# A change to a kernel

A Trainium2 kernel in raw Bass. Each change is traced through the code before it is run; then its result is given, and at the end why.

## The inputs

From the reference program:

~~~python
kernel_name = 'mk_gnn_resnorm_d4_gnn_r16_e42ae9'
~~~

The reference program's inputs, by name, type and shape:

~~~text
x: float32 [6250, 128]
src: int32 [100000]
dst: int32 [100000]
edge_attr_4: float32 [100000, 4]
edge_attr_8: float32 [100000, 8]
node_vec1: float32 [6250, 1]
L0_gnn_w_lin1_s: float32 [32, 32]
L0_gnn_w_lin1_v: float32 [32, 32]
L0_gnn_fc_w1: float32 [8, 64]
L0_gnn_fc_w2: float32 [64, 128]
L0_gnn_w_lin2_s: float32 [64, 32]
L0_gnn_w_lin2_v: float32 [64, 32]
L1_gnn_W0: float32 [128, 256]
L1_gnn_b0: float32 [256]
L1_gnn_W1: float32 [256, 256]
L1_gnn_b1: float32 [256]
L1_gnn_W2: float32 [256, 256]
L1_gnn_b2: float32 [256]
L1_gnn_W3: float32 [256, 128]
L1_gnn_b3: float32 [128]
L1_gnn_a0: float32 [1]
L1_gnn_a1: float32 [1]
L1_gnn_a2: float32 [1]
L1_gnn_g0: float32 [256]
L1_gnn_beta0: float32 [256]
L1_gnn_g1: float32 [256]
L1_gnn_beta1: float32 [256]
L1_gnn_g2: float32 [256]
L1_gnn_beta2: float32 [256]
L2_gnn_W_self: float32 [128, 128]
L2_gnn_b_self: float32 [128]
L2_gnn_W_neigh: float32 [128, 128]
L2_gnn_b_neigh: float32 [128]
L3_gnn_W_src: float32 [128, 128]
L3_gnn_W_dst: float32 [128, 128]
L3_gnn_att_src: float32 [2, 64]
L3_gnn_att_dst: float32 [2, 64]
L3_gnn_bias: float32 [128]
L3_gnn_prelu_w: float32 [128]
~~~

## The kernel

This version passes the check below. Parts that the changes do not touch are left out, as marked.

~~~python
import numpy as np
import concourse.bass as bass
from concourse import mybir
from contextlib import ExitStack
F32 = mybir.dt.float32
I32 = mybir.dt.int32
F16 = mybir.dt.float16
U32 = mybir.dt.uint32
ALU = mybir.AluOpType
ACT = mybir.ActivationFunctionType
AX = mybir.AxisListType
P = 128
N = 6250
E = 100000
D = 128
HID = 256
MUL = 32
NT = -(-N // P)
NB = NT + 1
# ... lines 20 to 23 left out
G8 = 8
NG = 104
RING = 4
NCH = NG * G8
assert NCH >= (TC * P + NB * (P - 1)) // P
SCG = TC // G8
REST = TC - SCG * G8
PW = 136
EV, SRC, LO = 128, 131, 132
# ... lines 33 to 37 left out
NEG = -1.0e38
SEGT = 5
NSEG = NB // SEGT
HEADS, CH = 2, 64
# ... lines 42 to 44 left out
        self.sem, self.n = sem, 0
class Steps:
    def __init__(self, eng, count):
        self.eng, self.c, self.turn, self.per, self.k = eng, count, None, 0, 0
    def loop(self, turn, per):
        self.turn, self.per, self.k = turn, per, 0
# ... lines 51 to 53 left out
        self.turn = None
# ... lines 55 to 63 left out
    def wait(self, but=0):
        self.eng.wait_ge(self.c.sem, self.reached() - but)
class Chip:
    def __init__(self, nc, ctx):
        self.nc, self.ctx = nc, ctx
        sb = self.sb
        self.ps = ctx.enter_context(nc.psum_tensor("ps", [P, 8, 512], F32))
        self.ident = sb("ident", [P, P])
        self.ones = sb("ones", [P, P])
        self.upper = sb("upper", [P, P])
# ... lines 74 to 79 stand in the diff
        self.rstd = sb("rstd", [P, NB])
        self.dinv = sb("dinv", [P, NB])
        self.idx = {k: sb(f"index_{k}", [P, NCH], I32) for k in ("dst", "src")}
        self.lo = {k: sb(f"place_{k}", [P, NCH]) for k in ("dst", "src")}
        self.bin_of = {k: sb(f"bin_of_{k}", [1, NCH], I32) for k in ("dst", "src")}
        self.rows = sb("rows", [P, 2, G8, GW])
# ... lines 86 to 88 left out
        sem = self.sem
        self.ready = sem("constants_ready")
        self.held = sem("held")
        self.dve = sem("dve_step")
# ... lines 93 to 95 left out
        self.store = sem("store_done")
# ... lines 97 to 102 left out
    def sb(self, name, shape, dt=F32):
        return self.ctx.enter_context(self.nc.sbuf_tensor(name, shape, dt))
    def sem(self, name):
        return Count(self.ctx.enter_context(self.nc.semaphore(name)))
# ... lines 107 to 109 left out
def tiles(ap, n, width):
    return ap.rearrange("(n p) f -> p n f", p=P)
def setup(c, A, s):
    nc = c.nc
    with nc.Block() as block:
        @block.gpsimd
        def _(pool):
# ... lines 117 to 121 left out
            pool.affine_select(out=c.ident[:, :], in_=c.ident[:, :], compare_op=ALU.not_equal, fill=1.0,
                               base=0, pattern=[[-1, P]], channel_multiplier=1)
            pool.affine_select(out=c.upper[:, :], in_=c.upper[:, :], compare_op=ALU.is_ge, fill=1.0,
                               base=0, pattern=[[-1, P]], channel_multiplier=1)
            pool.iota(c.iota[:, :], pattern=[[1, P]], base=0, channel_multiplier=0,
                      allow_small_or_imprecise_dtypes=True)
# ... lines 128 to 133 stand in the diff
        def _(dve):
            st = Steps(dve, c.dve)
            st(dve.memset(s.key["dst"][:, :], PADKEY))
# ... lines 137 to 149 left out
        def _(sp):
            sp.wait_ge(c.dve.sem, 2)
            for k in ("dst", "src"):
                sp.dma_start(s.key[k][:, 0:TC - 1], A[k + "_main"]).then_inc(s.keys_loaded.sem, 16)
                sp.dma_start(s.key[k][0:TAIL, TC - 1:TC], A[k + "_tail"]).then_inc(s.keys_loaded.sem, 16)
            sp.wait_ge(s.keys_loaded.sem, 64)
# ... lines 156 to 158 left out
    key, binf, lof, pos, base = s.key[k], s.binf, s.lof[k], s.pos[k], s.base[k]
    masks, runs = (s.mask, s.mask2), (s.run, s.run2)
    st = Steps(dve, c.dve)
# ... lines 162 to 190 left out
    half = NCH // 2
    for i, bank in enumerate((banks[3], banks[0])):
# ... lines 193 to 212 left out
    to, each = (s.pos_i, NCH) if k == "dst" else (pos, 1024)
# ... lines 214 to 221 left out
    half = NCH // 2
    for i, bank in enumerate((banks[3], banks[0])):
        last = pe.matmul(c.ps[0:1, bank, 0:half], c.ones[0:NT, 0:1], s.past[0:NT, i * half:(i + 1) * half],
                         start=True, stop=True)
# ... lines 226 to 230 left out
    st = Steps(dve, c.dve)
# ... lines 232 to 238 left out
        def _(dve):
            sort_dve(c, s, dve, "dst", (4, 5, 6, 7))
            fields(c, s, dve, "src", "dst", s.fld[:, :, 4], s.fld[:, :, 5])
        @block.tensor
        def _(pe):
            sort_pe(c, s, pe, (4, 5, 6, 7))
# ... lines 245 to 253 left out
        def _(act):
            width = 2 * G8 * PW
            view = s.dst_rows.rearrange("(p j) w -> p (j w)", p=P)
            src = c.pay[:, :, :, :].rearrange("p h g w -> p (h g w)")
            with act.Fori(0, NG // 2) as i:
                act.dma_start(view[:, bass.ds(i * width, width)], src).then_inc(s.prefilled.sem, 16)
# ... lines 260 to 263 left out
def groups(eng, total, body, ahead=0, per=2):
# ... lines 265 to 277 left out
def after(i, h, by=1, per=2):
# ... lines 279 to 283 left out
def at(q, per, start, n):
    if isinstance(q, int):
        return slice(q * per + start, q * per + start + n)
    return bass.ds(q * per + start, n)
# ... lines 288 to 335 left out
            st(dve.tensor_copy(s.run[:, :], s.key["dst"][:, :])).wait()
            st(dve.scalar_tensor_tensor(s.run[:, :], s.run[:, :], float(PADKEY), s.run[:, :], ALU.is_lt, ALU.mult)).wait()
            st(dve.scalar_tensor_tensor(s.vsrc, s.run[:, :], 256.0, s.lof["src"], ALU.mult, ALU.add)).wait()
# ... lines 339 to 387 left out
        def _(dve):
            st = Steps(dve, c.dve)
            st(dve.tensor_copy(s.kept_place, s.pos["src"]))
            st(dve.tensor_copy(s.kept_value, s.vsrc))
def split_src(c, s, dve):
    st = Steps(dve, c.dve)
# ... lines 394 to 401 left out
    v, st = c.nc.vector, Steps(dve, c.dve)
# ... lines 403 to 406 left out
    st(v.tensor_scalar(c.lo["src"][:, :], s.sum_i, -1.0, None, ALU.add)).wait()
    st(v.scalar_tensor_tensor(c.idx["src"][:, :], s.sums[:, 0, :], 4.0, s.sums[:, 1, :], ALU.mult, ALU.add))
def load_bins(c, eng, k, q):
    _, vals = c.nc.values_load_multi_w_load_instructions(
        c.bin_of[k][0:1, at(q, G8, 0, G8)], engines=[eng], min_val=0, max_val=NB - 1,
        skip_runtime_bounds_check_because="the sort makes them from 0 to NB - 1")
    return vals
# ... lines 414 to 416 left out
def add_chunk(c, dve, q, j, bin_, width, product):
    dve.wait_ge(c.mm.sem, q * G8 + (c.mm.n + j + 1))
    if not (first(q) and j == 0):
        dve.wait_ge(c.added.sem, q * G8 + (c.added.n + j))
    to = c.acc[:, bass.ds(bin_, 1), 0:width]
    c.nc.vector.tensor_tensor(to, to, product, ALU.add).then_inc(c.added.sem, 1)
# ... lines 423 to 470 left out
        def _(pool):
            def ready(q):
                c.hold(pool, c.idx_ready, c.idx_ready.n + q + 1)
                if q >= RING:
                    c.hold(pool, m.prod, m.prod.n + 2 * (q - RING + 1))
            gather(c, pool, "dst", table, lambda q, j: rows_of(q % RING)[:, j, :], ready)
# ... lines 477 to 552 left out
def gather(c, pool, k, table, to, ready, size=G8, per=RING):
    for q in range(NCH // size):
        ready(q)
        for j in range(size):
            t = q * size + j
            pool.indirect_dma_start(to(q, j), None, table,
# ... lines 559 to 564 stand in the diff
    if r < 2:
        return c.rows[:, r, j, 0:used]
# ... lines 567 to 579 stand in the diff
        def _(act):
            def value(q, r, j):
# ... lines 582 to 585 left out
                for i in range(2):
                    last = nc.scalar.activation(s.row_val[:, z, i, :], s.row_hot[:, z, :], ACT.Copy,
                                                scale=s.columns[:, 2 + i, at(q, per, n0 + j, 1)])
                last.then_inc(m.valued.sem, 1)
# ... lines 590 to 595 stand in the diff
                act.wait_ge(m.placed.sem, m.placed.n + NG * per)
                for i in range(2):
                    for b in range(2):
                        last = nc.scalar.activation(s.sums[:, i, b * half:(b + 1) * half],
                                                    c.ps[:, 4 + 2 * i + b, 0:half], ACT.Copy)
                last.then_inc(m.evicted.sem, 1)
        @block.gpsimd
        def _(pool):
            def ready(q):
                if q >= 2 * RING:
                    c.hold(pool, c.mm, c.mm.n + (q - 2 * RING + 1) * half_group)
            to = lambda q, j: row_of(c, s, q // 2 % RING, (q % 2) * half_group + j, used)[:, 0:width]
            gather(c, pool, k, table, to, ready, half_group, 2 * RING)
        @block.vector
        def _(dve):
            if before:
                before(dve)
            def column(q, r, j):
# ... lines 614 to 618 left out
                nc.vector.tensor_scalar(s.row_hot[:, z, :], s.narrow, s.columns[:, 0, at(q, per, n0 + j, 1)], None,
                                        ALU.is_equal).then_inc(m.column.sem, 1)
            def hot(i, r):
                q = RING * i + r
# ... lines 623 to 637 stand in the diff
        def _(pe):
            def place(t, r, opens=False, ends=False):
                pe.wait_ge(m.valued.sem, t + (m.valued.n + 1))
                for i in range(2):
                    for b in range(2):
# ... lines 643 to 650 stand in the diff
                        landed = c.gathered[2 * r + j // half_group]
                        pe.wait_ge(landed.sem, i * (16 * half_group) + (landed.n + 16 * half_group))
                    if not (first(q) and j < ahead):
                        pe.wait_ge(c.added.sem, q * G8 + (c.added.n + j - ahead + 1))
# ... lines 655 to 659 left out
            written_out(NG, product, RING)
# ... lines 661 to 667 stand in the diff
        m.evicted.n += last_
def node_product(c, s, feed, parts, part_width, products, steps, take):
# ... lines 670 to 737 left out
def one(k):
    return slice(k, k + 1) if isinstance(k, int) else bass.ds(k, 1)
def stats(c, s, st, k, ap):
    c.hold(st.eng, st.c, st.reached())
    return c.nc.vector.bn_stats(s.st6[:, one(k), :].rearrange("p a b -> p (a b)"), ap)
def moments(c, s, dve, width):
    v, st = c.nc.vector, Steps(dve, c.dve)
# ... lines 745 to 759 left out
def root(c, s, to, src, bias, width=None):
# ... lines 761 to 764 left out
        def _(act):
            if width:
                act.wait_ge(m.moments.sem, m.moments.n + 1)
            nc.scalar.activation(to, src, ACT.Sqrt, bias=bias).then_inc(m.rooted.sem, 1)
# ... lines 769 to 778 left out
def normalise(c, s, self_term=False, clear=False, table=None, out=None):
# ... lines 780 to 812 left out
def write_table(c, src, table, width):
    nc = c.nc
    with nc.Block() as block:
        @block.sync
        def _(sp):
            for g in range(NSEG):
                sp.dma_start(tiles(table, NB, width)[:, g * SEGT:(g + 1) * SEGT, :], seg(src, g)).then_inc(c.store.sem, 16)
            sp.wait_ge(c.store.sem, c.store.n + 16 * NSEG)
    c.store.n += 16 * NSEG
# ... lines 822 to 825 left out
        def _(dve):
            Steps(dve, c.dve)(nc.vector.memset(c.acc[:, :, :], value))
CUTS = (0, 8, 16, 24, 32, 40, 45, NT)
NCUT = len(CUTS) - 1
ROOT_GUESS = float(0x5f3759df)
def cut_of(k):
    g = max(i for i in range(NCUT) if CUTS[i] <= k)
    return g, k - CUTS[g]
# ... lines 834 to 838 left out
    n, of = CUTS[g + 1] - CUTS[g] - late, CUTS[g] - CUTS[g - 1]
    return range(CUTS[g - 1] + (i - late) * of // n, CUTS[g - 1] + (i - late + 1) * of // n)
def turn_tiles(c, s, pe, of, parts, weights, width, slots, apart=False):
    m = s.m
    def turn(k):
        if k >= 2:
            pe.wait_ge(m.back.sem, m.back.n + k - 1)
        for a in range(parts):
            last = pe.transpose(c.ps[:, k % 2, a * P:(a + 1) * P], of(k)[:, a * P:(a + 1) * P], c.ident[:, :])
        last.then_inc(m.turned.sem, 1)
# ... lines 849 to 867 left out
def cut_moments(c, s, st, g, width, sign=1.0):
# ... lines 869 to 876 left out
    st.wait(but=1)
# ... lines 878 to 881 left out
    guess = s.guess[:, t]
    st(v.tensor_scalar(guess, var.bitcast(I32), 1, None, ALU.arith_shift_right)).wait()
    v.tensor_scalar(c.rstd[:, t].bitcast(I32), guess, -1.0, ROOT_GUESS, ALU.mult, ALU.add).then_inc(s.m.moments.sem, 1)
def cut_root(c, s, st, g):
    t = slice(CUTS[g], CUTS[g + 1])
    st.eng.wait_ge(s.m.moments.sem, s.m.moments.n + g + 1)
    newton(st, c.rstd[:, t], c.mv[:, t, 1], s.newton[:, t]).then_inc(s.m.rooted.sem, 1)
# ... lines 889 to 894 left out
        last = eng.tensor_tensor(y, y, e, ALU.mult)
# ... lines 896 to 901 left out
    node = lambda k: c.acc[:, k, 0:HID]
# ... lines 903 to 906 left out
        def _(pe):
            turn_tiles(c, s, pe, node, parts, s.w[l], HID, slots)
# ... lines 909 to 957 left out
            def measure(k):
                dve.wait_ge(m.taken.sem, m.taken.n + k + 1)
                st(v.bn_stats(s.st6[:, k, :], node(k)))
# ... lines 961 to 985 left out
        def _(pool):
            st = Steps(pool, c.pool)
            for g in range(NCUT):
                cut_root(c, s, st, g)
        @block.sync
        def _(sp):
            for g in range(NCUT):
                sp.wait_ge(m.part.sem, m.part.n + CUTS[g + 1])
                t = slice(CUTS[g], CUTS[g + 1] if g < NCUT - 1 else NB)
                sp.dma_start(tiles(table, NB, HID)[:, t, :], c.acc[:, t, 0:HID]).then_inc(c.store.sem, 16)
            sp.wait_ge(c.store.sem, c.store.n + 16 * NCUT)
# ... lines 997 to 1004 left out
    node = lambda k: c.x[:, k, :]
    with nc.Block() as block:
        @block.tensor
        def _(pe):
            turn_tiles(c, s, pe, lambda k: c.acc[:, k, 0:HID], 2, s.lin2, 2 * MUL, 2, apart=True)
# ... lines 1010 to 1029 left out
            def measure(k):
                dve.wait_ge(m.taken.sem, m.taken.n + k + 1)
                st(v.bn_stats(s.st6[:, k, :], node(k)))
            def rows(g):
                t = slice(CUTS[g], CUTS[g + 1])
                dve.wait_ge(m.part.sem, m.part.n + CUTS[g + 1])
                v.tensor_tensor(c.acc[:, t, 0:D], c.x[:, t, :], spread(c.dinv[:, t], D),
                                ALU.mult).then_inc(m.joined.sem, 1)
# ... lines 1038 to 1080 left out
        def _(sp):
            for g in range(NCUT):
                t = slice(CUTS[g], CUTS[g + 1] if g < NCUT - 1 else NB)
                sp.wait_ge(m.joined.sem, m.joined.n + g + 1)
                sp.dma_start(tiles(table, NB, D)[:, t, :], c.acc[:, t, 0:D]).then_inc(c.store.sem, 16)
            sp.wait_ge(c.store.sem, c.store.n + 16 * NCUT)
# ... lines 1087 to 1092 left out
def residual_glue(c, s, table):
# ... lines 1094 to 1096 left out
    node = lambda k: c.x[:, k, :]
    with nc.Block() as block:
        @block.tensor
        def _(pe):
            turn_tiles(c, s, pe, lambda k: c.acc[:, k, 0:HID], 2, s.w3, D, slots)
# ... lines 1102 to 1121 left out
            def measure(k):
                dve.wait_ge(m.taken.sem, m.taken.n + k + 1)
                st(v.bn_stats(s.st6[:, k, :], node(k)))
# ... lines 1125 to 1145 left out
        def _(pool):
            st = Steps(pool, c.pool)
            for g in range(NCUT):
# ... lines 1149 to 1151 left out
                pool.wait_ge(m.rooted.sem, m.rooted.n + g + 1)
                t = slice(CUTS[g], CUTS[g + 1])
                pool.tensor_tensor(c.mv[:, t, 0], c.mv[:, t, 0], c.rstd[:, t], ALU.mult).then_inc(m.centred.sem, 1)
        @block.sync
        def _(sp):
            for g in range(NCUT):
                sp.wait_ge(m.part.sem, m.part.n + CUTS[g + 1])
                t = slice(CUTS[g], CUTS[g + 1] if g < NCUT - 1 else NB)
                sp.dma_start(tiles(table, NB, D)[:, t, :], c.x[:, t, :]).then_inc(c.store.sem, 16)
            sp.wait_ge(c.store.sem, c.store.n + 16 * NCUT)
    c.store.n += 16 * NCUT
    for x in (m.turned, m.back, m.multiplied, m.taken, m.part):
# ... lines 1164 to 1169 stand in the diff
        st(c.nc.vector.bn_stats(s.st6[:, one(k), :].rearrange("p a b -> p (a b)"),
                                c.x[:, one(k), :].rearrange("p a b -> p (a b)")))
    st.end(NB)
    st.wait()
def add_gat(c, s):
    nc = c.nc
    with nc.Block() as block:
        @block.vector
        def _(dve):
# ... lines 1179 to 1184 left out
            for g in range(0, NSEG, 2):
# ... lines 1186 to 1204 left out
                for k in range(2):
                    x, a, t = one_of(k)
                    st.wait(but=1)
# ... lines 1208 to 1245 stand in the diff
    with nc.Block() as block:
        @block.scalar
        def _(act):
            def masked(i, r, b):
                q = RING * i + r
                if b == 0:
                    act.wait_ge(c.hot_ready.sem, q + (c.hot_ready.n + 1))
                    nc.scalar.activation(s.mask8[:, :, :], hot_of(r), ACT.Copy, scale=-1.0,
                                         bias=1.0).then_inc(m.masked.sem, 1)
# ... lines 1255 to 1274 left out
            def body(i, r):
# ... lines 1276 to 1280 left out
                nc.scalar.activation(heads(s.wt)[:, :, :, CH], s.z[:, :, :], ACT.Exp).then_inc(m.powered.sem, 1)
                if nxt(i, r):
# ... lines 1283 to 1288 stand in the diff
            factor(0, 0)
            written_out(NG, body, RING)
        @block.gpsimd
        def _(pool):
            def ready(q):
                if q >= RING:
                    c.hold(pool, m.weighted, m.weighted.n + q - RING + 1)
            gather(c, pool, "dst", table, lambda q, j: ring_rows(c, q % RING, width)[:, j, :], ready)
        @block.vector
        def _(dve):
            st = Steps(dve, c.dve)
            def hot(i, r):
# ... lines 1301 to 1303 left out
                nc.vector.tensor_tensor(hot_of(r), c.iota[:, :].unsqueeze(1).broadcast_to([P, G8, P]),
                                        c.lo["dst"][:, at(q, G8, 0, G8)].unsqueeze(2).broadcast_to([P, G8, P]),
                                        ALU.is_equal).then_inc(c.hot_ready.sem, 1)
            def chunk_max(i, r, b):
                q = RING * i + r
                dve.wait_ge(m.flipped.sem, q * 4 + (m.flipped.n + b + 1))
                nc.vector.tensor_reduce(s.mx8[:, 2 * b:2 * b + 2, :].rearrange("p j a -> p (j a)"),
                                        c.ps[:, b % 2, :].rearrange("p (k e) -> p k e", e=P),
# ... lines 1312 to 1320 stand in the diff
                top, ou, ad = s.top[:, r % 2, :, :], s.ou[:, :, :, :], s.nt8[:, :, 0:2]
                pen = s.new_bin[:, at(q, G8, 0, G8)]
# ... lines 1323 to 1369 left out
            def body(i, r):
# ... lines 1371 to 1381 left out
                bins = load_bins(c, mybir.EngineType.DVE, "dst", q)
                for j in range(G8):
                    if nxt(i, r) and j < 5:
# ... lines 1385 to 1390 stand in the diff
            for step in range(5):
# ... lines 1392 to 1397 left out
        def _(pe):
# ... lines 1399 to 1427 left out
            def product(i, r):
# ... lines 1429 to 1432 left out
                for j in range(G8):
                    before = j - 3 if j >= 3 else (-2, -1, -3)[j]
                    if not (first(q) and before < 0):
                        pe.wait_ge(c.added.sem, q * 2 * G8 + (c.added.n + 2 * before + 2))
                    pe.matmul(c.ps[:, 5 + j % 3, 0:width], hot_of(r)[:, j, :], s.wt[:, j, :],
                              start=True, stop=True).then_inc(c.mm.sem, 1)
                    if nxt(i, r, 2):
# ... lines 1440 to 1445 stand in the diff
            look_up(0, 0)
            for j in range(G8):
# ... lines 1448 to 1453 stand in the diff
    for x in (m.scaled, m.flipped, m.reduced):
# ... lines 1455 to 1457 left out
def prepare_weights(c, s):
    nc = c.nc
    v = nc.vector
    with nc.Block() as block:
        @block.sync
        def _(sp):
            sp.wait_ge(c.store.sem, c.store.n)
        @block.scalar
        def _(act):
            act.wait_ge(c.load.sem, c.load.n)
            nc.scalar.activation(s.sig[:, :], s.sig[:, :], ACT.Exp, scale=-1.0).then_inc(s.m.rooted.sem, 1)
        @block.vector
        def _(dve):
# ... lines 1471 to 1474 left out
            st(v.tensor_scalar(s.fc2[:, :], s.fc2[:, :], SILU_NORM * 64 ** -0.5, None, ALU.mult))
# ... lines 1476 to 1485 stand in the diff
            for l in range(3):
# ... lines 1487 to 1492 left out
def gnn(nc, A, out, upto=None):
    with ExitStack() as ctx:
        c = Chip(nc, ctx)
        s = Scratch()
        sb = c.sb
        flat = c.acc[:, :, :].rearrange("p n w -> p (n w)")
        at_ = [0]
        def lay(width, dt=F32):
# ... lines 1501 to 1512 left out
        s.fld = sb("fld", [P, TC, 6])
# ... lines 1514 to 1518 left out
        s.base = {k: sb(f"base_{k}", [P, NB]) for k in ("dst", "src")}
# ... lines 1520 to 1524 left out
        s.ex = s.hot_v[:, :, :, :].rearrange("p j a n -> p (j a n)")[:, 0:2 * SEGT * HID].rearrange(
            "p (g n w) -> p g n w", g=2, n=SEGT)
# ... lines 1527 to 1537 left out
        s.ut = sb("ut", [P, 2, 4 * P])
        s.ut4 = s.ut[:, :, :].rearrange("p a n -> p (a n)").rearrange("p (r n) -> p r n", r=4)
        s.ex2 = (s.hot_v[:, :, :, :].rearrange("p j a n -> p (j a n)"),
# ... lines 1541 to 1547 stand in the diff
        s.sums = fld[:, 0:2 * NCH].rearrange("p (k t) -> p k t", k=2)
        s.sum_i, s.sum_h = (fld[:, i * NCH:(i + 1) * NCH].bitcast(I32) for i in (2, 3))
# ... lines 1550 to 1553 left out
        s.col_hot = free[:, 0:4 * NCH // 2].bitcast(F16).rearrange("p (r t) -> p r t", r=4)
        s.row_hot = s.u[:, :, :].rearrange("p a n -> p (a n)")[:, 0:4 * P // 2].bitcast(F16).rearrange(
# ... lines 1556 to 1561 stand in the diff
        s.drop = sb("drop", [P, G8, HEADS])
        s.factor = sb("factor", [P, 2, G8, HEADS])
        s.nt8 = sb("nt8", [P, G8, 2 * HEADS])
# ... lines 1565 to 1567 left out
        s.nt = sb("nt", [P, NB, HEADS])
        s.rcnt = sb("rcnt", [P, NB])
# ... lines 1570 to 1576 stand in the diff
        s.fc2 = sb("fc2", [64, P])
        s.lin2 = sb("lin2", [P, 4 * MUL])
# ... lines 1579 to 1585 left out
        s.wself, s.wneigh = sb("wself", [P, D]), sb("wneigh", [P, D])
        s.bself, s.bneigh = sb("bself", [P, D]), sb("bneigh", [P, D])
        s.wg, s.wdst = sb("wg", [P, D + 4]), sb("wdst", [P, D])
        s.att, s.attw = sb("att", [P, 2, D]), sb("attw", [P, 2, D])
        s.bias, s.prelu = sb("bias", [P, D]), sb("prelu", [P, D])
# ... lines 1591 to 1593 left out
        s.weights = [(s.lin1[0:MUL, 0:MUL], A["L0_gnn_w_lin1_s"]),
# ... lines 1595 to 1600 left out
                     (s.w[0][:, :], A["L1_gnn_W0"]), (halves(s.w[1]), two(A["L1_gnn_W1"])),
                     (halves(s.w[2]), two(A["L1_gnn_W2"])), (halves(s.w3), two(A["L1_gnn_W3"])),
# ... lines 1603 to 1609 stand in the diff
        for i in range(3):
            s.weights += [(s.lin1[MUL + i:P:3, MUL * (i + 1):MUL * (i + 2)], A["L0_gnn_w_lin1_v"]),
                          (s.b[i][:, :], each(A[f"L1_gnn_b{i}"])), (s.gain[i][:, :], each(A[f"L1_gnn_g{i}"])),
                          (s.shift[i][:, :], each(A[f"L1_gnn_beta{i}"])), (s.sig[:, i:i + 1], each(A[f"L1_gnn_a{i}"]))]
        dram = lambda name, shape: nc.dram_tensor(name, shape, F32, kind="Internal").ap()
# ... lines 1615 to 1617 left out
        t4, t5 = dram("table_gcn3", (NB * P, HID)), dram("table_mean", (NB * P, D))
        t6 = dram("table_gat", (NB * P, D + HEADS))
# ... lines 1620 to 1623 left out
        s.turned, s.passed, s.binned = c.sem("ends_turned"), c.sem("ends_passed"), c.sem("chunks_binned")
# ... lines 1625 to 1641 left out
        m.fed = c.sem("tile_fed")
        m.turned = c.sem("tile_turned")
        m.back = c.sem("turned_tile_back")
        m.multiplied = c.sem("tile_multiplied")
        m.taken = c.sem("tile_taken")
        m.rooted = c.sem("root_taken")
# ... lines 1648 to 1653 stand in the diff
        m.joined = c.sem("segment_joined")
# ... lines 1655 to 1657 left out
        m.weighted = c.sem("rows_weighted")
# ... lines 1659 to 1664 stand in the diff
    t0, t1, t2, t3, t4, t5, t6 = tables
    ps, acc, x = c.ps, c.acc, c.x
    v = nc.vector
    def flat(ap):
        return ap.rearrange("p a b -> p (a b)")
    def dump():
        with nc.Block() as block:
            @block.sync
            def _(sp):
                sp.dma_start(tiles(out[0:(NT - 1) * P, :], 0, 0), x[:, 0:NT - 1, :]).then_inc(c.store.sem, 16)
                sp.dma_start(out[(NT - 1) * P:N, :], x[0:LASTN, NT - 1, :]).then_inc(c.store.sem, 16)
                sp.wait_ge(c.store.sem, c.store.n + 32)
# ... lines 1677 to 1689 left out
        def _(dve):
            v.memset(acc[:, :, :], 0.0)
            Steps(dve, c.dve)(v.memset(s.prod[:, :, :], 1.0))
# ... lines 1693 to 1706 left out
    with nc.Block() as block:
        @block.vector
        def _(dve):
# ... lines 1710 to 1745 stand in the diff
_PLAIN = ["x", "L0_gnn_w_lin1_s", "L0_gnn_w_lin1_v", "L0_gnn_fc_w1", "L0_gnn_fc_w2", "L0_gnn_w_lin2_s",
# ... lines 1747 to 1773 left out
~~~

## The check

Each version is built for the chip and then run in the instruction-level simulator with its race detector on. The run must end, and the outputs must be finite and agree with the reference within bounds. A version can fail by a data race, a semaphore race, a deadlock, NaN or inf, wrong values, a read of memory that it has not written, or a refusal by the build. The simulator fills memory that was never written with NaN and refuses most reads of bytes that still belong to an earlier tile. The race detector takes semaphore waits and drains, with what follows from them, as order. Queue order serves between TensorE's matmuls and transposes, except in the row-tile case below; on another engine it does not order a compute instruction's write after an earlier compute instruction's read, whatever the distance. It also counts as data races, when nothing orders them, two engines on one PSUM bank and 32-partition quadrant, reads included; two matmuls from different row tiles of one tiling mode into one bank and quadrant; and two Pool instructions in which different Q7 cores both read or both write the same 16 partitions, the cores being counted from each operand's start partition. A wait on an engine's compute instruction covers its earlier compute instructions. Most reads of SBUF or PSUM bytes last written under another tensor's name are refused, padding included.

## Change 1, to the kernel above

~~~diff
--- before.py
+++ after.py
@@ -74,6 +74,7 @@
         self.iota = sb("iota", [P, P])
         self.iota_b = sb("iota_b", [P, NB])
         self.eps = sb("eps", [P, 1])
+        self.own = sb("own", [P, 1])
         self.x = sb("x", [P, NB, D])
         self.acc = sb("acc", [P, NB, AW])
         self.mv = sb("mv", [P, NB, 2])
@@ -128,6 +129,8 @@
             pool.iota(c.iota_b[:, :], pattern=[[1, NB]], base=0, channel_multiplier=0,
                       allow_small_or_imprecise_dtypes=True)
             pool.iota(c.iota_c[:, :], pattern=[[1, NCH]], base=0, channel_multiplier=0,
+                      allow_small_or_imprecise_dtypes=True)
+            pool.iota(c.own[:, :], pattern=[[0, 1]], base=0, channel_multiplier=1,
                       allow_small_or_imprecise_dtypes=True)
             pool.memset(c.eps[:, :], EPS).then_inc(c.ready.sem, 1)
         @block.vector
@@ -559,6 +562,7 @@
                                     bass.IndirectOffsetOnAxis(ap=c.idx[k][:, t:t + 1], axis=0)
                                     ).then_inc(c.gathered[q % per].sem, 16)
 LAG = 2
+OWN = 132
 def row_of(c, s, r, j, used):
     if used <= GW // 2:
         return c.rows[:, r % 2, j, (r // 2) * (GW // 2):(r // 2) * (GW // 2) + used]
@@ -567,13 +571,13 @@
     more = c.pay[:, :, :, :].rearrange("p h j w -> p (h j w)") if r == 2 else \
         s.hot_v[:, :, :, :].rearrange("p j a n -> p (j a n)")
     return more[:, j * HID:j * HID + used]
-def aggregate(c, s, k, table, width, used, columns=(0, 0), before=None):
+def aggregate(c, s, k, table, width, used, columns=(0, 0), before=None, bins=None):
     nc = c.nc
     n0, per = columns
     half, half_group = NCH // 2, G8 // 2
     m = s.m
     step = G8 // per if per else 0
-    ahead = 4 if per else G8
+    ahead = 4 if per or bins is not None else G8
     last_ = n0 + per * NG == NCH
     with nc.Block() as block:
         @block.scalar
@@ -590,6 +594,12 @@
             def body(i, r):
                 for j in range(per):
                     value(RING * i + r, r, j)
+            if bins is not None:
+                for k in range(NT):
+                    act.wait_ge(m.turned.sem, m.turned.n + k + 1)
+                    if k >= 4:
+                        act.wait_ge(m.multiplied.sem, m.multiplied.n + k - 3)
+                    nc.scalar.activation(s.ut4[:, k % 4, 0:P], c.ps[:, 4 + k % 2, 0:P], ACT.Copy).then_inc(m.back.sem, 1)
             if per:
                 written_out(NG, body, RING)
             if per and last_:
@@ -623,15 +633,31 @@
                 if not (first(i) and r < 2):
                     dve.wait_ge(c.mm.sem, q * G8 + (c.mm.n - G8))
                 one_hot(c, r % 2, c.lo[k][:, at(q, G8, 0, G8)].unsqueeze(2))
+            def own(k):
+                dve.wait_ge(m.multiplied.sem, m.multiplied.n + k + 1)
+                nc.vector.tensor_tensor(c.acc[:, k, OWN:OWN + D], c.ps[:, 6 + k % 2, 0:D], s.bself[:, :],
+                                        ALU.add).then_inc(m.taken.sem, 1)
+            def penalties():
+                st = Steps(dve, c.dve)
+                dve.wait_ge(m.sent.sem, m.sent.n + 32)
+                st(nc.vector.tensor_copy(s.bin_all[:, :], s.bin_i[:, :]))
+                st(nc.vector.memset(s.new_bin[:, :], 1.0)).wait()
+                st(nc.vector.tensor_tensor(s.new_bin[:, 1:NCH], s.bin_all[:, 1:NCH], s.bin_all[:, 0:NCH - 1],
+                                           ALU.not_equal)).wait()
+                st(nc.vector.tensor_scalar(s.new_bin[:, :], s.new_bin[:, :], NEG, None, ALU.mult))
             def reduce(i, r):
                 q = RING * i + r
-                bins = load_bins(c, mybir.EngineType.DVE, k, q)
+                numbers = load_bins(c, mybir.EngineType.DVE, k, q)
                 for j in range(G8):
                     if per and j % step == 0:
                         column(q, r, j // step)
-                    add_chunk(c, dve, q, j, bins[j], used, c.ps[:, j % ahead:j % ahead + 1, 0:used])
+                    add_chunk(c, dve, q, j, numbers[j], used, c.ps[:, j % ahead:j % ahead + 1, 0:used])
                     if j == half_group - 1 and after(i, r, 1, RING):
                         hot(*after(i, r, 1, RING))
+                if bins is not None and q % 2 == 0 and 2 <= q < 2 * NT + 2:
+                    own(q // 2 - 1)
+                if bins is not None and q == 9:
+                    penalties()
             hot(0, 0)
             written_out(NG, reduce, RING)
         @block.tensor
@@ -643,8 +669,20 @@
                         last = pe.matmul(c.ps[:, 4 + 2 * i + b, 0:half], s.row_val[:, r, i, :],
                                          s.col_hot[:, r, b * half:(b + 1) * half], start=opens, stop=ends)
                 last.then_inc(m.placed.sem, 1)
+            def turn(k):
+                if k >= 2:
+                    pe.wait_ge(m.back.sem, m.back.n + k - 1)
+                pe.transpose(c.ps[:, 4 + k % 2, 0:P], c.x[:, k, :], c.ident[:, :]).then_inc(m.turned.sem, 1)
+            def multiply(k):
+                pe.wait_ge(m.back.sem, m.back.n + k + 1)
+                if k >= 2:
+                    pe.wait_ge(m.taken.sem, m.taken.n + k - 1)
+                pe.matmul(c.ps[:, 6 + k % 2, 0:D], s.ut4[:, k % 4, 0:P], s.wself[:, :], start=True,
+                          stop=True).then_inc(m.multiplied.sem, 1)
             def product(i, r):
                 q = RING * i + r
+                if bins is not None and q < 2 * NT:
+                    turn(q // 2) if q % 2 == 0 else multiply(q // 2)
                 pe.wait_ge(c.hot_ready.sem, q + (c.hot_ready.n + 1))
                 for j in range(G8):
                     if j % half_group == 0:
@@ -661,7 +699,18 @@
             if per:
                 for z in range(LAG):
                     place(NG * per - LAG + z, (RING * per + z - LAG) % 4, ends=last_ and z == LAG - 1)
+        @block.sync
+        def _(sp):
+            if bins is not None:
+                sp.dma_start(bins, c.bin_of["dst"][:, :]).then_inc(m.sent.sem, 16)
+                sp.wait_ge(m.sent.sem, m.sent.n + 16)
+                sp.dma_start(s.bin_i[:, :], bins[0, :].partition_broadcast(P)).then_inc(m.sent.sem, 16)
+                sp.wait_ge(m.sent.sem, m.sent.n + 32)
     end_pass(c, 2 * RING)
+    if bins is not None:
+        for x in (m.turned, m.back, m.multiplied, m.taken):
+            x.n += NT
+        m.sent.n += 32
     if per:
         for x in (m.column, m.valued, m.placed):
             x.n += NG * per
@@ -1164,6 +1213,150 @@
         x.n += NT
     for x in (m.centred, m.moments, m.rooted):
         x.n += NCUT
+NORMAL, TURN, MULTIPLY, ROWS = 14, 16, 17, 18
+def mean_glue(c, s, table):
+    nc = c.nc
+    v, m = nc.vector, s.m
+    node = lambda k: c.x[:, k, :]
+    part = lambda k: s.ut4[:, k % 4, P:2 * P]
+    width = D + HEADS
+    shelf = lambda g: s.ex2[g % 2][:, 0:(CUTS[g + 1] - CUTS[g]) * width].rearrange("p (n w) -> p n w", w=width)
+    with nc.Block() as block:
+        @block.tensor
+        def _(pe):
+            def turn(k):
+                if k >= 2:
+                    pe.wait_ge(m.back.sem, m.back.n + k - 1)
+                pe.transpose(c.ps[:, k % 2, 0:P], c.acc[:, k, 0:P], c.ident[:, :]).then_inc(m.turned.sem, 1)
+            def multiply(k):
+                pe.wait_ge(m.back.sem, m.back.n + k + 1)
+                if k >= 2:
+                    pe.wait_ge(m.taken.sem, m.taken.n + k - 1)
+                pe.matmul(c.ps[:, 2 + k % 2, 0:D], s.ut4[:, k % 4, 0:P], s.wneigh[:, :], start=True,
+                          stop=True).then_inc(m.multiplied.sem, 1)
+            def turn_node(k):
+                pe.wait_ge(m.part.sem, m.part.n + k + 1)
+                if k >= 2:
+                    pe.wait_ge(m.node_back.sem, m.node_back.n + k - 1)
+                pe.transpose(c.ps[:, 4 + k % 2, 0:P], node(k), c.ident[:, :]).then_inc(m.node_turned.sem, 1)
+            def multiply_node(k):
+                pe.wait_ge(m.node_back.sem, m.node_back.n + k + 1)
+                if k >= 2:
+                    pe.wait_ge(m.node_taken.sem, m.node_taken.n + k - 1)
+                pe.matmul(c.ps[:, 6 + k % 2, 0:D + 4], s.u4[:, k % 4, :], s.wg[:, :], start=True,
+                          stop=True).then_inc(m.node_multiplied.sem, 1)
+            turn(0)
+            turn(1)
+            for k in range(NT + ROWS):
+                if k < NT:
+                    multiply(k)
+                if k + 2 < NT:
+                    turn(k + 2)
+                if 0 <= k - TURN < NT:
+                    turn_node(k - TURN)
+                if 0 <= k - MULTIPLY < NT:
+                    multiply_node(k - MULTIPLY)
+        @block.scalar
+        def _(act):
+            def back(k):
+                act.wait_ge(m.turned.sem, m.turned.n + k + 1)
+                if k >= 4:
+                    act.wait_ge(m.multiplied.sem, m.multiplied.n + k - 3)
+                nc.scalar.activation(s.ut4[:, k % 4, 0:P], c.ps[:, k % 2, 0:P], ACT.Copy).then_inc(m.back.sem, 1)
+            def normal(k):
+                g, i = cut_of(k)
+                if i == 0:
+                    act.wait_ge(m.centred.sem, m.centred.n + g + 1)
+                nc.scalar.activation(node(k), node(k), ACT.Identity, scale=c.rstd[:, k:k + 1],
+                                     bias=c.mv[:, k, 0:1]).then_inc(m.part.sem, 1)
+            def node_back(k):
+                act.wait_ge(m.node_turned.sem, m.node_turned.n + k + 1)
+                if k >= 4:
+                    act.wait_ge(m.node_multiplied.sem, m.node_multiplied.n + k - 3)
+                nc.scalar.activation(s.u4[:, k % 4, :], c.ps[:, 4 + k % 2, 0:P], ACT.Copy).then_inc(m.node_back.sem, 1)
+            def rows(k):
+                g, i = cut_of(k)
+                act.wait_ge(m.node_multiplied.sem, m.node_multiplied.n + k + 1)
+                if i == 0 and g >= 2:
+                    act.wait_ge(m.shelf[g % 2].sem, m.shelf[g % 2].n + 16 * (g // 2))
+                nc.scalar.activation(shelf(g)[:, i, :], c.ps[:, 6 + k % 2, 0:width], ACT.Copy)
+                nc.scalar.activation(s.nt[:, k, :], c.ps[:, 6 + k % 2, width:width + HEADS],
+                                     ACT.Copy).then_inc(m.node_taken.sem, 1)
+            for k in range(NT + ROWS):
+                if k < NT:
+                    back(k)
+                if 0 <= k - NORMAL < NT:
+                    normal(k - NORMAL)
+                if 0 <= k - ROWS < NT:
+                    rows(k - ROWS)
+                if 0 <= k - TURN < NT:
+                    node_back(k - TURN)
+        @block.vector
+        def _(dve):
+            st = Steps(dve, c.dve)
+            def take(k):
+                dve.wait_ge(m.multiplied.sem, m.multiplied.n + k + 1)
+                v.scalar_tensor_tensor(part(k), c.ps[:, 2 + k % 2, 0:D], s.rcnt[:, k:k + 1], c.acc[:, k, OWN:OWN + D],
+                                       ALU.mult, ALU.add).then_inc(m.taken.sem, 1)
+            def bias(k):
+                dve.wait_ge(m.taken.sem, m.taken.n + k + 1)
+                v.scalar_tensor_tensor(part(k), s.bneigh[:, :], s.has[:, k:k + 1], part(k), ALU.mult,
+                                       ALU.add).then_inc(m.shifted.sem, 1)
+            def residual(k):
+                dve.wait_ge(m.shifted.sem, m.shifted.n + k + 1)
+                v.scalar_tensor_tensor(node(k), part(k), 0.0, node(k), ALU.max, ALU.add).then_inc(m.cut.sem, 1)
+            def measure(k):
+                dve.wait_ge(m.cut.sem, m.cut.n + k + 1)
+                st(v.bn_stats(s.st6[:, k, :], node(k)))
+                g = cut_of(k)[0]
+                if k == CUTS[g + 1] - 1:
+                    cut_moments(c, s, st, g, D, -1.0)
+            st(v.tensor_scalar(s.has[:, :], c.acc[:, :, D], 0.0, None, ALU.is_gt))
+            st(v.tensor_scalar(s.rcnt[:, :], c.acc[:, :, D], 1.0, None, ALU.max)).wait()
+            st(v.reciprocal(s.rcnt[:, :], s.rcnt[:, :])).wait()
+            for k in range(NT + 3):
+                if k < NT:
+                    take(k)
+                if 0 <= k - 1 < NT:
+                    bias(k - 1)
+                if 0 <= k - 2 < NT:
+                    residual(k - 2)
+                if 0 <= k - 3 < NT:
+                    measure(k - 3)
+                if k == 4:
+                    v.memset(s.nt[:, NT:NB, :], 0.0)
+                    v.memset(s.top[:, :, :, :], NEG)
+                    v.tensor_scalar(s.bin_hot, s.bin_all[0:NB, :], c.own[0:NB, :], None, ALU.is_equal)
+        @block.gpsimd
+        def _(pool):
+            st = Steps(pool, c.pool)
+            for g in range(NCUT):
+                t = slice(CUTS[g], CUTS[g + 1])
+                cut_root(c, s, st, g)
+                pool.wait_ge(m.rooted.sem, m.rooted.n + g + 1)
+                pool.tensor_tensor(c.mv[:, t, 0], c.mv[:, t, 0], c.rstd[:, t], ALU.mult).then_inc(m.centred.sem, 1)
+                pool.wait_ge(m.taken.sem, m.taken.n + CUTS[g + 1])
+                pool.memset(c.acc[:, t, :], 0.0)
+            pool.memset(c.acc[:, NT:NB, :], 0.0)
+        @block.sync
+        def _(sp):
+            for g in range(NCUT):
+                sp.wait_ge(m.node_taken.sem, m.node_taken.n + CUTS[g + 1])
+                sp.dma_start(tiles(table, NB, width)[:, CUTS[g]:CUTS[g + 1], :], shelf(g)
+                             ).then_inc(m.shelf[g % 2].sem, 16)
+            sp.dma_start(tiles(table, NB, width)[:, NT:NB, 0:D], c.x[:, NT:NB, :]).then_inc(c.store.sem, 16)
+            sp.dma_start(tiles(table, NB, width)[:, NT:NB, D:width], c.x[:, NT:NB, 0:HEADS]).then_inc(c.store.sem, 16)
+            sp.wait_ge(c.store.sem, c.store.n + 32)
+            for h in range(2):
+                sp.wait_ge(m.shelf[h].sem, m.shelf[h].n + 16 * ((NCUT + 1 - h) // 2))
+    c.store.n += 32
+    for h in range(2):
+        m.shelf[h].n += 16 * ((NCUT + 1 - h) // 2)
+    for x in (m.turned, m.back, m.multiplied, m.taken, m.part, m.shifted, m.cut, m.node_turned, m.node_back,
+              m.node_multiplied, m.node_taken):
+        x.n += NT
+    for x in (m.centred, m.moments, m.rooted):
+        x.n += NCUT
 def tile_stats(c, s, dve, st):
     with dve.Fori(0, NB) as k:
         st.loop(k, 1)
@@ -1208,38 +1401,12 @@
                     st(nc.vector.tensor_tensor(x, x, a, ALU.add))
             st.wait()
             tile_stats(c, s, dve, st)
-def bin_starts(c, s):
-    nc = c.nc
-    half = NCH // 2
-    with nc.Block() as block:
-        @block.vector
-        def _(dve):
-            st = Steps(dve, c.dve)
-            st(nc.vector.tensor_copy(s.bin_row[0:1, :], c.bin_of["dst"][:, :])).wait()
-            dve.sem_inc(s.m.fed.sem, 1)
-            dve.wait_ge(s.m.turned.sem, s.m.turned.n + 1)
-            for i in range(2):
-                st(nc.vector.tensor_copy(s.bin_all[:, i * half:(i + 1) * half], c.ps[:, i, 0:half]))
-            st(nc.vector.memset(s.new_bin[:, :], 1.0)).wait()
-            st(nc.vector.tensor_tensor(s.new_bin[:, 1:NCH], s.bin_all[:, 1:NCH], s.bin_all[:, 0:NCH - 1],
-                                       ALU.not_equal)).wait()
-            st(nc.vector.tensor_scalar(s.new_bin[:, :], s.new_bin[:, :], NEG, None, ALU.mult))
-            nc.vector.memset(s.top[:, :, :, :], NEG)
-            nc.vector.memset(c.acc[:, :, :], 0.0)
-        @block.tensor
-        def _(pe):
-            pe.wait_ge(s.m.fed.sem, s.m.fed.n + 1)
-            for i in range(2):
-                last = pe.matmul(c.ps[:, i, 0:half], c.ones[0:1, :], s.bin_row[0:1, i * half:(i + 1) * half],
-                                 start=True, stop=True)
-            last.then_inc(s.m.turned.sem, 1)
-    s.m.fed.n += 1
-    s.m.turned.n += 1
 def attend(c, s, table):
     nc = c.nc
     m = s.m
     HW = CH + 1
     width = HEADS * HW
+    half = NCH // 2
     nxt = lambda i, r, by=1: after(i, r, by, RING)
     hot_of = lambda r: c.hot[:, r, :, :] if r < 2 else s.hot_more[:, r - 2, :, :]
     heads = lambda ap: ap.rearrange("p j (h u) -> p j h u", h=HEADS)
@@ -1283,6 +1450,12 @@
                     masked(*nxt(i, r), 3)
                     turned(*nxt(i, r))
                     factor(*nxt(i, r))
+            for a in range(HEADS):
+                for b in range(2):
+                    act.wait_ge(m.listed.sem, m.listed.n + 2)
+                    last = nc.scalar.activation(s.nt_of[:, b * half:(b + 1) * half, a], c.ps[:, (6, 7, 0, 1)[2 * a + b], 0:half],
+                                                ACT.Copy)
+            last.then_inc(m.listed.sem, 1)
             for b in range(4):
                 masked(0, 0, b)
             turned(0, 0)
@@ -1312,9 +1485,7 @@
                                         AX.X, ALU.max).then_inc(m.reduced.sem, 1)
             def node_scores(i, r):
                 q = RING * i + r
-                bins = load_bins(c, mybir.EngineType.DVE, "dst", q)
-                for j in range(G8):
-                    nc.vector.tensor_copy(s.nt8[:, j:j + 1, 0:2], s.nt[:, bass.ds(bins[j], 1), :])
+                nc.vector.tensor_copy(s.nt8[:, :, 0:2], s.nt_of[:, at(q, G8, 0, G8), :])
                 st(nc.vector.tensor_copy(s.top[:, r % 2, 0, :], s.top[:, 1 - r % 2, G8, :]))
             def running_max(i, r, step):
                 q = RING * i + r
@@ -1385,6 +1556,9 @@
                         running_max(*nxt(i, r), j)
                     add(q, r, j, bins[j])
             hot(0, 0)
+            dve.wait_ge(m.node_turned.sem, m.node_turned.n + 1)
+            nc.vector.tensor_copy(s.scores_t[:, :], c.ps[0:NB, 5, 0:HEADS * P]).then_inc(m.listed.sem, 1)
+            dve.wait_ge(m.listed.sem, m.listed.n + 3)
             node_scores(0, 0)
             for b in range(4):
                 chunk_max(0, 0, b)
@@ -1440,6 +1614,15 @@
                         turn(*nxt(i, r, 2), j)
                 if nxt(i, r):
                     look_up(*nxt(i, r))
+            for a in range(HEADS):
+                last = pe.transpose(c.ps[0:NB, 5, a * P:(a + 1) * P], s.nt[:, :, a], c.ident[:, :])
+            last.then_inc(m.node_turned.sem, 1)
+            pe.wait_ge(m.listed.sem, m.listed.n + 1)
+            for a in range(HEADS):
+                for b in range(2):
+                    last = pe.matmul(c.ps[:, (6, 7, 0, 1)[2 * a + b], 0:half], s.scores_t[:, a * P:(a + 1) * P],
+                                     s.bin_hot[:, b * half:(b + 1) * half], start=True, stop=True)
+            last.then_inc(m.listed.sem, 1)
             for j in range(G8):
                 turn(0, 0, j)
             flip(0, 0)
@@ -1448,6 +1631,8 @@
                 turn(0, 1, j)
             written_out(NG, product, RING)
     end_pass(c, RING)
+    m.node_turned.n += 1
+    m.listed.n += 3
     c.added.n += NCH
     for x in (m.turned, m.back):
         x.n += 2 * NG
@@ -1476,10 +1661,12 @@
             scale = 0.25 * (2 * MUL) ** -0.5
             st(v.tensor_scalar(s.lin2[:, :], s.lin2[:, :], scale, None, ALU.mult)).wait()
             st(v.tensor_scalar(s.lin2[0:MUL, 0:MUL], s.lin2[0:MUL, 0:MUL], 3 ** -0.5, None, ALU.mult))
-            st(v.tensor_tensor(s.attw[:, 0, :], s.wg[:, 0:D], s.att[:, 0, :], ALU.mult))
+            heads = lambda ap: ap.rearrange("p (h u) -> p h u", h=HEADS)
+            of = heads(s.wg[:, 0:D + HEADS])
+            st(v.tensor_tensor(heads(s.attw[:, 0, :]), of[:, :, 0:CH], heads(s.att[:, 0, :]), ALU.mult))
             st(v.tensor_tensor(s.attw[:, 1, :], s.wdst[:, :], s.att[:, 1, :], ALU.mult)).wait()
-            st(v.tensor_reduce(s.wg[:, D:D + 4], s.attw[:, :, :].rearrange("p a (h u) -> p (a h) u", h=HEADS),
-                               AX.X, ALU.add))
+            st(v.tensor_reduce(of[:, :, CH], heads(s.attw[:, 0, :]), AX.X, ALU.add))
+            st(v.tensor_reduce(s.wg[:, D + HEADS:D + 2 * HEADS], heads(s.attw[:, 1, :]), AX.X, ALU.add))
             dve.wait_ge(s.m.rooted.sem, s.m.rooted.n + 1)
             st(v.tensor_scalar(s.sig[:, :], s.sig[:, :], 1.0, None, ALU.add)).wait()
             st(v.reciprocal(s.sig[:, :], s.sig[:, :])).wait()
@@ -1541,7 +1728,9 @@
                  c.pay[:, :, :, :].rearrange("p h j w -> p (h j w)"))
         s.st6 = sb("st6", [P, NB, 6])
         fld = s.fld[:, :, :].rearrange("p t w -> p (t w)")
-        s.new_bin, s.bin_all, s.bin_row = (fld[:, i * NCH:(i + 1) * NCH] for i in range(3))
+        s.new_bin, s.bin_all = fld[:, 0:NCH], fld[:, 2 * NCH:3 * NCH]
+        s.bin_i = fld[:, NCH:2 * NCH].bitcast(I32)
+        s.u4 = s.u[:, :, :].rearrange("p a n -> p (a n)").rearrange("p (r n) -> p r n", r=4)
         kept = c.pay[:, :, :, :].rearrange("p h j w -> p (h j w)")
         s.kept_place, s.kept_value = (kept[:, i * TC:(i + 1) * TC] for i in range(2))
         s.columns = fld[:, 0:4 * NCH].rearrange("p (k t) -> p k t", k=4)
@@ -1556,6 +1745,9 @@
             "p (r n) -> p r n", r=4)
         s.row_val = s.ut[:, :, :].rearrange("p a n -> p (a n)")[:, 0:4 * P].bitcast(F16).rearrange(
             "p (r k n) -> p r k n", r=4, k=2)
+        s.nt_of = fld[:, NCH + 2 * G8 * P:3 * NCH + 2 * G8 * P].rearrange("p (t a) -> p t a", a=HEADS)
+        s.scores_t = s.ut[0:NB, :, :].rearrange("p a n -> p (a n)")[:, 0:HEADS * P]
+        s.bin_hot = s.ex2[0][0:NB, 2 * G8 * P:2 * G8 * P + NCH]
         s.hot_more = fld[:, NCH:NCH + 2 * G8 * P].rearrange("p (h j n) -> p h j n", h=2, j=G8)
         s.top = sb("top", [P, 2, G8 + 1, HEADS])
         s.ou = sb("ou", [P, 2, G8, HEADS])
@@ -1570,7 +1762,7 @@
         s.ndinv = sb("ndinv", [P, NB])
         s.newton = sb("newton", [P, NB])
         s.degree = sb("degree", [P, NB])
-        s.guess = s.nt[:, :, :].rearrange("p n h -> p (n h)")[:, 0:NB].bitcast(I32)
+        s.guess = sb("guess", [P, NB], I32)
         s.has = sb("has", [P, NB])
         s.lin1 = sb("lin1", [P, P])
         s.fc1 = sb("fc1", [8, 64])
@@ -1603,7 +1795,8 @@
                      (s.b3[:, :], each(A["L1_gnn_b3"])),
                      (s.wself[:, :], A["WsT"]), (s.wneigh[:, :], A["WnT"]),
                      (s.bself[:, :], each(A["L2_gnn_b_self"])), (s.bneigh[:, :], each(A["L2_gnn_b_neigh"])),
-                     (s.wg[:, 0:D], A["L3_gnn_W_src"]), (s.wdst[:, :], A["L3_gnn_W_dst"]),
+                     (s.wg[:, 0:D + HEADS].rearrange("p (h u) -> p h u", h=HEADS)[:, :, 0:CH],
+                      A["L3_gnn_W_src"].rearrange("k (h u) -> k h u", h=HEADS)), (s.wdst[:, :], A["L3_gnn_W_dst"]),
                      (s.att[:, 0, :], each(A["L3_gnn_att_src"].rearrange("h u -> (h u)"))),
                      (s.att[:, 1, :], each(A["L3_gnn_att_dst"].rearrange("h u -> (h u)"))),
                      (s.bias[:, :], each(A["L3_gnn_bias"])), (s.prelu[:, :], each(A["L3_gnn_prelu_w"]))]
@@ -1648,6 +1841,13 @@
         m.moments = c.sem("moments_ready")
         m.part = c.sem("segment_ready")
         m.centred = c.sem("segment_centred")
+        m.node_turned = c.sem("node_turned")
+        m.node_back = c.sem("turned_node_back")
+        m.node_multiplied = c.sem("node_multiplied")
+        m.node_taken = c.sem("node_rows_taken")
+        m.sent = c.sem("bins_sent")
+        m.listed = c.sem("scores_listed")
+        m.shelf = [c.sem(f"shelf_stored_{h}") for h in range(2)]
         m.shifted = c.sem("segment_shifted")
         m.cut = c.sem("segment_cut")
         m.powered = c.sem("exponential_taken")
@@ -1659,6 +1859,7 @@
         m.ea = [c.sem(f"edge_scalars_loaded_{h}") for h in range(2)]
         m.sc = [c.sem(f"rows_scattered_{h}") for h in range(2)]
         m.pay = [c.sem(f"payload_loaded_{r}") for r in range(4)]
+        s.bins = nc.dram_tensor("bins_of_chunks", (1, NCH), I32, kind="Internal").ap()
         run(c, A, s, out, (t0, t1, t2, t3, t4, t5, t6), upto)
 def run(c, A, s, out, tables, upto):
     nc = c.nc
@@ -1710,36 +1911,10 @@
             st = Steps(dve, c.dve)
             for r in range(2):
                 st(v.memset(c.rows[:, :, :, r * (GW // 2) + D:r * (GW // 2) + D + 1], 1.0))
-    aggregate(c, s, "src", t5, D, D + 1)
-    with nc.Block() as block:
-        @block.vector
-        def _(dve):
-            st = Steps(dve, c.dve)
-            st(v.tensor_scalar(s.has[:, :], acc[:, :, D], 0.0, None, ALU.is_gt))
-            st(v.tensor_scalar(s.rcnt[:, :], acc[:, :, D], 1.0, None, ALU.max)).wait()
-            st(v.reciprocal(s.rcnt[:, :], s.rcnt[:, :]))
-    def feed_mean(k, slot):
-        nc.scalar.activation(s.u[:, slot, 0:D], flat(acc[:, one(k), 0:D]), ACT.Copy, scale=s.rcnt[:, one(k)])
-        return nc.scalar.activation(s.u[:, slot, D:2 * D], flat(x[:, one(k), :]), ACT.Copy)
-    def take_mean(st, k, bank):
-        t, y = s.ex[:, 0, 0, 0:D], flat(x[:, one(k), :])
-        st(v.scalar_tensor_tensor(t, s.bneigh[:, :], s.has[:, one(k)], ps[:, bank, 0:D], ALU.mult, ALU.add)).wait()
-        st(v.tensor_tensor(t, t, s.bself[:, :], ALU.add)).wait()
-        st(v.scalar_tensor_tensor(y, t, 0.0, y, ALU.max, ALU.add))
-        return stats(c, s, st, k, y)
-    node_product(c, s, feed_mean, 2, P, [(0, s.wneigh[:, :], 0, D, True, False), (1, s.wself[:, :], 0, D, False, True)],
-                 3, take_mean)
-    normalise(c, s, table=t5)
+    aggregate(c, s, "src", t5, D, D + 1, bins=s.bins)
+    mean_glue(c, s, t6)
     if upto == 2:
         return dump()
-    def take_gat(st, k, bank):
-        to = flat(acc[:, one(k), 0:D + HEADS]).rearrange("p (h u) -> p h u", h=HEADS)
-        st(v.tensor_copy(to[:, :, 0:CH], ps[:, bank, 0:D].rearrange("p (h u) -> p h u", h=HEADS)))
-        st(v.tensor_copy(to[:, :, CH], ps[:, bank, D:D + HEADS]))
-        return v.tensor_copy(flat(s.nt[:, one(k), :]), ps[:, bank, D + HEADS:D + 2 * HEADS])
-    node_product(c, s, feed_x, 1, P, [(0, s.wg[:, :], 0, D + 4, True, True)], 2, take_gat)
-    write_table(c, acc[:, :, 0:D + HEADS], t6, D + HEADS)
-    bin_starts(c, s)
     attend(c, s, t6)
     add_gat(c, s)
     normalise(c, s, out=out)
~~~

### Trace

1. Hunks in order.
- Chip and setup: `own`, a [P,1] iota of the partition number.
- `aggregate`: parameter `bins`, `ahead` = 4 when it is set. ACT copies, DVE `own`/`penalties`, PE `turn`/`multiply` in banks 4–7, two SP DMAs through DRAM.
- `mean_glue`: new, uses all 8 banks, `ut4`, `u4`, two shelves, and stores t6.
- `bin_starts` removed.
- `attend`: a prologue builds `nt_of` through banks 5, 6, 7, 0, 1; `node_scores` reads it.
- `prepare_weights`: head-interleaved `wg`.
- Views `bin_i`, `u4`, `nt_of`, `scores_t`, `bin_hot`; `guess` becomes its own tensor; eight semaphores; `run` is rewired.

2. Sizes. NT = 49, NB = 50, NG = 104, NCH = 832, and the last tile range is 4 wide. TC is 782 by 100000/128, so `fld` has 4692 words. `new_bin` is 0..832, `bin_i` 832..1664, `bin_all` 1664..2496, `hot_more` 832..2880, `nt_of` 2880..4544. `hot_more` overwrites `bin_i` and `bin_all` only in `attend`, after `bin_hot` has been made from `bin_all` in `mean_glue`. `nt_of` fits and is clear of `hot_more`. New space is about 204 bytes per partition, so no sum is taken.

3. OWN columns 132..260 need AW of at least 260. AW's line is left out. Counting uses column 128 and `add_chunk` writes 0:129, so `own` and `add_chunk` touch disjoint columns.

4. `aggregate`, banks and counts. Do products still reach banks 4–7? DVE reads `c.ps[:, j % ahead...]` with `ahead` 4, hence banks 0–3; the matching matmul line is left out. The PE wait `j - ahead + 1` adapts with the same variable. q=0: turn(0) into bank 4. q=1: multiply(0) waits `back` 1, writes bank 6. q=4: turn(2) waits `back` 1, so bank 4 was read. q=5: multiply(2) waits `taken` 1, so bank 6 was read. q=97: multiply(48). ACT k=4 waits `multiplied` 1 before reusing `ut4` slot 0. `own(k)` comes at q=2k+2, the last at q=98 < 104.

5. Can PE and DVE lock here? multiply(k) at q=2k+1 needs own(k-2), which sits in DVE group 2k-2. That group needs only PE groups already issued. ACT needs turn(k) and multiply(k-4). There is no cycle. Each of the four counts gains 49, as `x.n += NT` says.

6. `penalties` at q=9 waits `sent` +32. SP writes DRAM, waits 16, reads back, so the read-back follows the landed write. DVE: copy and memset, `.wait()` covers both; the compare waits; the scale works in place. `numbers` replaces the local `bins`, so `bins is not None` means the parameter. Whether `written_out` hands Python ints is in a left-out line; `at` accepts them.

7. `mean_glue`, PE against ACT. ACT iteration k: back(k), normal(k-14), rows(k-18), node_back(k-16). PE iteration k: multiply(k), turn(k+2), turn_node(k-16), multiply_node(k-17). back(k) needs turn(k) from PE iteration k-2; that iteration's turn_node(k-18) needs normal(k-18) from ACT iteration k-4. rows(k-18) needs multiply_node(k-18) in PE iteration k-1, which needs node_back(k-18) in ACT iteration k-2. PE iteration k-1 also needs back(k-1), already issued. All dependencies point backward.

8. Could normal(0) wait for a moment that needs later ACT work? It comes at ACT iteration 14. measure(7) is DVE iteration 10, behind take(10), which needs back(10). For the second cut, normal(8) is at iteration 22 and measure(15) at DVE iteration 18. For the last, normal(45) is at iteration 59, and every back (0..48) is issued by then. The lag is sufficient.

9. `part(k)` has four slots on DVE. Does take(4) overwrite slot 0 while residual(0) may still read it? Queue order does not cover that. DVE iteration 3 holds measure(0), which waits `m.cut.n + 1`, an increment of residual(0). For k=20, measure(16) in iteration 19 does the same. The bias and residual reads have `taken` and `shifted` waits.

10. Clearing `acc`: Pool waits `taken` for CUTS[g+1]. take(k) followed `multiplied`, which followed `back` and `turned`, so the transposes of those tiles have read. The whole-column reads for `has` and `rcnt` precede take(0) on DVE, and the wait covers them, tile 49 included. This replaces the memset in `bin_starts`; `top` is memset at k == 4.

11. In-place normalisation: ACT waits `centred`, which follows `moments`, which follows DVE's bn_stats of the cut. PE waits `part` before turn_node. Scale and bias have been prepared by Pool as in `residual_glue`. `guess` no longer shares `nt`, which ACT now fills while DVE forms moments.

12. Shelves: at most 8 × 130 = 1040 words. `bin_hot` at 2048..2880 of the same `hot_v` does not overlap; the full width of `hot_v` is unseen, though at least 2560. ACT at g=2 waits shelf[0] ≥ 16, g=4 ≥ 32, g=6 ≥ 48. Final waits are 64 and 48, matching four and three stores. `node_taken` rides on the second ACT copy and covers the first. The pad tile of t6 comes from `x`'s pad tile, as written to the earlier table; its initial write is left out.

13. `wg`: `of` is [P,2,65]; source scores go to columns 64 and 129, destination scores to 130 and 131. The matmul yields 132 columns; `rows` takes 0:130 to the table and 130:132 to `nt`. This equals the layout `take_gat` built. Both reduces follow the `.wait()` on `attw`.

14. `attend` prologue: transposes of `nt[:, :, a]` ([128,50]) give [50,128] in bank 5, 256 columns, within 512. DVE copies to `scores_t` and brings `listed` to +1; PE multiplies K=50 by 416 columns into banks 6, 7, 0, 1 and brings +2; ACT copies and brings +3; DVE proceeds. The three increments form one chain, so no wait can be met by a different one. `bin_hot` is one-hot over bins 0..49, and `nt` tile 49 was zeroed, so the product picks the right score and no NaN multiplies in.

15. Can PE overwrite banks 0, 1, 6, 7 before ACT reads? Bank 5's product follows PE's `listed` wait. Products in 6 and 7 need weights that follow ACT's later exponentials. Flips land in banks 0 and 1, as `chunk_max` shows; their waits are left out, but the masked inputs come from ACT after its copies. The bank of `turn` is unseen. ACT's copies come after its wait on `listed` +2, so `scores_t` has been read.

16. `node_scores` drops eight dynamic copies for one slice copy, before the counted `top` copy; a wait on that covers it. The `fed` wait went with `bin_starts`, whose work moved behind block ends. Unsemaphored DVE memsets and `bin_hot` at k == 4 are followed by measures on DVE, then the block end before `attend`. The Trainium skill does not say what a block end drains; DVE's later counted steps, which the cut moments wait on, cover these writes.

17. No printed line yields a fault. The riskiest new access is the reuse of `part` slots, closed by `dve.wait_ge(m.cut.sem, m.cut.n + k + 1)`; next are the `attend` banks 0 and 1, whose closing lines are partly unseen. The expected outcome is a pass, with residual risk in unseen sizes and aliases.

Verdict before the run: it passes the check (chance of passing: 80 in 100).

### Result

The version passed the check.

## Why change 1 passed

A near version failed with a data race:

~~~text
RaceCondition: Single-core race (core 0)
WRITE(nt) without proper synchronization with prior op WRITE(nt) which is Activation instruction #6446, but this WRITE is only synchronized with Activation instructions through #6443.
Prior Instruction I-112574 : ACT Activation out=[dt.float32@nt_set+16:[[100, 128], [1, 2]]] in=[dt.float32@ps_set+3202:[[4096, 128], [1, 2]], 0, 1, 0] func=ActivationFunctionType.Copy  update:S[node_rows_taken]++1
[cut]
~~~

From that version to this one:

~~~diff
--- before.py
+++ after.py
@@ -1763,5 +1763,5 @@
         s.newton = sb("newton", [P, NB])
         s.degree = sb("degree", [P, NB])
-        s.guess = s.nt[:, :, :].rearrange("p n h -> p (n h)")[:, 0:NB].bitcast(I32)
+        s.guess = sb("guess", [P, NB], I32)
         s.has = sb("has", [P, NB])
         s.lin1 = sb("lin1", [P, P])
~~~

The easiest break is the scratch `s.guess`. ACT's `rows(k)` in `mean_glue` writes `s.nt[:, k, :]` while DVE's `cut_moments` still writes guesses for later cuts. The line `s.guess = sb("guess", [P, NB], I32)` gives them separate bytes.

In the near version `guess` was the first 50 words of `nt`. The message's ACT operand starts at `nt_set+16`, tile 8, and its input `ps_set+3202` is bank 6 column 130 (6·512+130), so it is `rows(8)`, ACT iteration 26. The later WRITE is cut off; it is likely the shift into `guess` for cut 16..24, words 16 to 23, which overlap tiles 8 to 11. It follows `measure(23)` in DVE iteration 26, where `take(26)` has waited, through `multiplied`, for `back(26)`.

ACT issues `back(26)`, `normal(12)`, then the two copies of `rows(8)`: from #6443 to #6446, exactly the message's gap. Nothing orders the two writes.

The rule, from the message and the check, is that overlapping writes need synchronisation, those between TensorE's matmuls and transposes apart, except in the row-tile case. In the old kernel `take_gat` filled `nt` in a `node_product` call of its own, after `normalise`; no printed line runs `cut_moments` beside it, so that phase boundary was likely the protection. On a chip a clobbered score or guess is possible, not run.

The trace in hindsight. The forecast was right. Step 11 decided it: "`guess` no longer shares `nt`, which ACT now fills while DVE forms moments". The near version's run shows just that overlap. Step 17 ranked the `part` slots as riskiest; their `m.cut` wait does close them, but the exposed place was the one in step 11. Steps 3, 4, 12 and 15 rested on left-out lines: the width AW, the product's bank, the size of `hot_v`, and the waits of the flips with the bank of `turn`; the pass settles them for the simulator only. Step 16's doubt about the block end is likewise settled only there.

To carry over. When a change fuses phases so that one engine fills a tensor while another still works, check every scratch view aliased onto that tensor: the phase boundary may have been its only protection.
